# A change to a kernel

A Trainium2 kernel in raw Bass. Each change is traced through the code before it is run; then its result is given, and at the end why.

## The inputs

From the reference program:

~~~python
kernel_name = 'mk_conv_preact_d1_conv_nchw192_ee3bb5'
~~~

The reference program's inputs, by name, type and shape:

~~~text
x: float32 [8, 192, 128, 128]
L0_conv_Wi: float32 [64, 192]
L0_conv_bi: float32 [64]
L0_conv_W_ih: float32 [192, 64]
L0_conv_W_hh: float32 [192, 64]
L0_conv_b_ih: float32 [192]
L0_conv_b_hh: float32 [192]
L0_conv_Wo: float32 [192, 64]
L0_conv_bo: float32 [192]
~~~

## The kernel

This version passes the check below. Parts that the changes do not touch are left out, as marked.

~~~python
import concourse.bass as bass
from concourse import mybir
from contextlib import ExitStack
def gru_scan_2d_kernel(nc: bass.Bass, x, wi_t, bi, w_ih_t, w_hh_t, b_ih, b_hh, wo_t, bo,
                       avg_part, sel_low, sel_high_a, sel_high_b, out):
    fp32 = mybir.dt.float32
    ALU = mybir.AluOpType
    ACT = mybir.ActivationFunctionType
    B, C, HH, WW = x.shape
    D = wi_t.shape[1]
    P = 128
    EPS = 1e-5
    PX = HH * WW
    PAIRS = B // 2
    T = WW
    N2 = 2 * HH
    HALF = WW // 2
    TILE = 512
    ROWS = TILE // WW
    TILES = PX // TILE
    XW = 3 * TILE
    BW = 16
    NB = WW // BW
    CLOW = P
    CHIGH = C - CLOW
    SPART = C * PX // P
    CHUNK = 768
    CPI = SPART // CHUNK
    CHUNKS = 2 * CPI
    BNF = CHUNK // 2
    NSTAT = 2 * CPI
    PRO = SPART // XW
    N_WEIGHT_LOADS = 6 + 2 * (7 + 3 * 4)
    WSLOTS = 9
    PSLOTS = 4
    SXS = 6
    XPS = 3
    XFS = 3
    TSLOTS = 14
    EDGE = 32
# ... lines 41 to 44 left out
    seq_next = nc.dram_tensor("seq_next", [P, NB, HH, BW], fp32).ap()
    ident_dram = nc.dram_tensor("ident_dram", [D, D], fp32).ap()
    hsum_last = [nc.dram_tensor(f"hsum_last{i}", [P, NB, HH, BW], fp32).ap() for i in range(2)]
    S_GROUPS, S_MEANS, S_CHANNELS, S_DEVIATION, S_WEIGHTS, S_BIAS = (64, 65), 66, 67, 68, 69, 70
    PROJECT_FROM = 71
# ... lines 50 to 52 left out
    UNITS = 3 * TILES
    finish_tile_of = [j if k == 0 else TILES - 1 - j for j in range(TILES // 2) for k in range(2)]
    ACT_UNITS_UNTIL = 66
    unit_at = {t: t - 3 for t in range(3, ACT_UNITS_UNTIL)}
    N_ACT = len(unit_at)
    N_DVE = UNITS - N_ACT
# ... lines 59 to 69 left out
    SQUARES = (64, 32, 16, 0)
# ... lines 71 to 73 left out
    def square_pieces(k):
        p = SQUARES[k]
        q = SQUARES[k - 1] if k else HH
        pieces = [(slice(p // BW, q // BW), slice(p, HH))]
        if k:
            pieces.append((slice(q // BW, NB), slice(p, q)))
        return pieces
    PIECES = sum(len(square_pieces(k)) for k in range(3))
    BORDER = [(slice(1, NB), slice(8, 16)), (slice(0, 1), slice(16, HH)), (slice(0, 1), slice(0, 16)),
              (slice(1, NB), slice(0, 8))]
    BORDER_STEPS = [(120, 124), (T, 120), (T, T), (T, T)]
    FIRST_BORDER_AT = 125
# ... lines 86 to 92 left out
    CLEARS = len(clear_at) + len(BORDER)
    ctx = ExitStack()
    with ctx:
        def sb(name, shape, dt=fp32):
            return ctx.enter_context(nc.sbuf_tensor(name, shape, dt))
        def sem(name):
            return ctx.enter_context(nc.semaphore(name))
        seq = sb("seq", [P, NB, HH, BW])
        hsum = sb("hsum", [P, NB, HH, BW])
        work = sb("work", [P, WSLOTS * XW])
        ident = sb("ident", [P, D])
        ones = sb("ones", [P, 1])
        bn = sb("bn", [P, 2, NSTAT * 6])
        h = sb("h", [P, 2, 2, N2])
        r = sb("r", [P, 2, N2])
        z = sb("z", [P, 2, N2])
        v = sb("v", [P, 2, N2])
        wi_low = sb("wi_low", [P, D])
        wi_high = sb("wi_high", [P, P])
        wa = sb("wa", [P, D])
        wb = sb("wb", [P, D])
        wc = sb("wc", [P, P])
        wh = sb("wh", [P, 3, D])
        wx = sb("wx", [P, 3, D])
        wo_a = sb("wo_a", [P, P])
        wo_b = sb("wo_b", [P, P])
        wo_c = sb("wo_c", [P, P])
        s_avg = sb("s_avg", [P, P])
        s_low = sb("s_low", [P, P])
        s_ha = sb("s_ha", [P, P])
        s_hb = sb("s_hb", [P, P])
        bih = sb("bih", [P, 3])
        bhh = sb("bhh", [P, 3])
        brz = sb("brz", [P, 2])
        bi2 = sb("bi2", [P, 1])
        bo_low = sb("bo_low", [P, 1])
        bo_high = sb("bo_high", [P, 1])
        bo_unit = sb("bo_unit", [P, 2])
        mv = sb("mv", [P, 2, 2])
        sm = sb("sm", [P, 12, 3])
        bseq = sb("bseq", [P, 1])
        x0 = work[:, :].rearrange("p (s k n) -> p s k n", s=WSLOTS, k=3)
        sx = work[:, 0:XPS * XW].rearrange("p (s n) -> p s n", s=SXS)
        xp = work[:, 0:XPS * XW].rearrange("p (s k n) -> p s k n", s=XPS, k=3)
        xf = work[:, XPS * XW:(XPS + XFS) * XW].rearrange("p (s k n) -> p s k n", s=XFS, k=3)
        at = (XPS + XFS) * XW
        hs = work[:, at:at + 4 * TILE].rearrange("p (s b r w) -> p s b r w", s=2, b=NB, r=2 * ROWS)
        at += 4 * TILE
        stage = work[:, at:at + 4 * TILE].rearrange("p (s b r w) -> p s b r w", s=2, b=NB, r=2 * ROWS)
        assert (HH - EDGE) * BW == XW
        xe = [xp[:, s] for s in range(XPS)]
        xe += [seq[:, b, EDGE:HH, :].rearrange("p r w -> p (r w)").rearrange("p (k n) -> p k n", k=3)
               for b in reversed(range(NB))]
        xe += [xf[:, s] for s in range(XFS)]
        assert len(xe) == TSLOTS
        last_read = [max(T - 1 - BW // 2 * b, T - 1 - EDGE // 2) for b in reversed(range(NB))]
        xe_at = {}
        for s in range(XPS):
            xe_at.setdefault(s, []).append(s)
        for s, step in enumerate(last_read):
            if step < T - 1:
                xe_at.setdefault(step + 2 + (s if step + 2 + s < T and s < 6 else 0), []).append(XPS + s)
        bank = [ctx.enter_context(nc.psum_tensor(f"bank{i}", [P, TILE], fp32)) for i in range(8)]
        rx_ps = [bank[0], bank[3]]
        hn_ps = [bank[1], bank[4]]
        z_ps = [bank[2], bank[5]]
        fin_ps = [bank[0:3], bank[3:6]]
        proj_ps = bank[6:8]
        next_ps = bank[6]
        unit_ps = bank[7]
        stat_ps = bank[6]
        w_loaded = sem("w_loaded")
        w_zeroed = sem("w_zeroed")
        w_ready = sem("w_ready")
        pro_loaded = [sem(f"pro_loaded{i}") for i in range(PSLOTS)]
        pro_used = [sem(f"pro_used{i}") for i in range(PSLOTS)]
        x0_loaded = [sem(f"x0_loaded{i}") for i in range(WSLOTS)]
        x0_used = sem("x0_used")
        seq_written = sem("seq_written")
        sx_loaded = [sem(f"sx_loaded{i}") for i in range(SXS)]
        sx_used = sem("sx_used")
        xp_loaded = [sem(f"xp_loaded{i}") for i in range(XPS)]
        xp_used = sem("xp_used")
        high_ready = sem("high_ready")
        straight_ready = sem("straight_ready")
        staged = sem("staged")
        stage_stored = [sem(f"stage_stored{i}") for i in range(2)]
        seq_fetched = sem("seq_fetched")
        border_fetched = [sem(f"border_fetched{i}") for i in range(4)]
        hsum_dumped = [sem(f"hsum_dumped{i}") for i in range(3)]
        border_dumped = [sem(f"border_dumped{i}") for i in range(4)]
        hsum_cleared = sem("hsum_cleared")
        hs_loaded = [sem(f"hs_loaded{i}") for i in range(2)]
        xf_loaded = [sem(f"xf_loaded{i}") for i in range(XFS)]
        xf_stored = [sem(f"xf_stored{i}") for i in range(XFS)]
        unit_ready = sem("unit_ready")
        unit_begun = sem("unit_begun")
        ident_zeroed = sem("ident_zeroed")
        ident_written = sem("ident_written")
        ident_loaded = sem("ident_loaded")
        unit_added = sem("unit_added")
        unit_finished = sem("unit_finished")
        xe_loaded = [sem(f"xe_loaded{i}") for i in range(TSLOTS)]
        xe_stored = [sem(f"xe_stored{i}") for i in range(TSLOTS)]
        fin_ready = sem("fin_ready")
        x_finished = sem("x_finished")
        stat_dve = sem("stat_dve")
        stat_pe = sem("stat_pe")
        stat_sd = sem("stat_sd")
        x_rn_ready = [sem(f"x_rn_ready{c}") for c in range(2)]
        x_z_ready = [sem(f"x_z_ready{c}") for c in range(2)]
        pre_r = [sem(f"pre_r{c}") for c in range(2)]
        pre_n = [sem(f"pre_n{c}") for c in range(2)]
        pre_z = [sem(f"pre_z{c}") for c in range(2)]
        r_ready = [sem(f"r_ready{c}") for c in range(2)]
        z_ready = [sem(f"z_ready{c}") for c in range(2)]
        n_ready = [sem(f"n_ready{c}") for c in range(2)]
        t1_ready = [sem(f"t1_ready{c}") for c in range(2)]
        t2_ready = [sem(f"t2_ready{c}") for c in range(2)]
        u_ready = [sem(f"u_ready{c}") for c in range(2)]
        h_ready = [sem(f"h_ready{c}") for c in range(2)]
        v_ready = [sem(f"v_ready{c}") for c in range(2)]
        h_added = [sem(f"h_added{c}") for c in range(2)]
        NSD = 17
        NSP = 3
        def state_before(g, t):
            return (T + 1) * g + t + 1
        def units_by_act(g, u):
            return N_ACT * (g - 1) + min(u, N_ACT)
        def units_by_dve(g, u):
            return N_DVE * (g - 1) + max(u - N_ACT, 0)
# ... lines 224 to 236 left out
        def as_pair(buf, c):
            return buf.rearrange("p (s d) -> p s d", d=2) if c == 0 else buf.rearrange("p (d b w) -> p d b w", d=2, b=NB)
        def rows_of(i):
            first = ROWS * i
            if first < HALF:
                return slice(2 * first, 2 * (first + ROWS) - 1, 2)
            top = 2 * (T - 1 - first) + 1
            low = top - 2 * ROWS
            return slice(top, low if low >= 0 else None, -2)
        def rows_among_eight(i):
            return slice(0, 2 * ROWS - 1, 2) if ROWS * i < HALF else slice(2 * ROWS - 1, None, -2)
        def eight_rows(q):
            return slice(2 * ROWS * q, 2 * ROWS * (q + 1))
        def columns(rows, side):
            v = rows.rearrange("p b r (w s) -> p r b w s", s=2)
            return v[:, :, :, :, 0] if side == 0 else v[:, :, ::-1, ::-1, 1]
        def natural(ps, side):
            return ps.rearrange("p (r s b w) -> p r s b w", r=ROWS, s=2, b=NB)[:, :, side]
        def blocked(ps, side):
            return ps.rearrange("p (b r w s) -> p r b w s", b=NB, r=ROWS, s=2)[:, :, :, :, side]
        def half(tile, side):
            rows = tile.rearrange("p (r w) -> p r w", r=ROWS)
            rows = rows[:, :, 0:HALF] if side == 0 else rows[:, :, WW - 1:HALF - 1:-1]
            return rows.rearrange("p r (b w) -> p r b w", b=NB)
        LOW = slice(0, D)
        HIGH = slice(D, P)
        def image_lanes(a, n):
            return (LOW, HIGH)[a], (LOW, HIGH)[1 - a if 3 * n < N_ACT else a]
        def unit_bias(u):
            return bo_high[:, 0:1] if u % 3 == 2 else bo_unit[:, u % 3:u % 3 + 1]
# ... lines 267 to 269 left out
            def load_x(tile, pair, i, loaded):
                px = slice(i * TILE, (i + 1) * TILE)
                images = slice(2 * pair, 2 * pair + 2)
                sp.dma_start(tile[:, 0:2, :], x_px[images, 0:CLOW, px].rearrange("b c n -> c b n")).then_inc(loaded, 16)
                for k in range(2):
                    sp.dma_start(tile[k * D:(k + 1) * D, 2, :], x_px[2 * pair + k, CLOW:C, px]).then_inc(loaded, 16)
            def load_chunk(pair, n):
                k = CHUNKS * (pair - 1) + n
                if n >= SXS:
                    sp.wait_ge(sx_used, k - SXS + 1)
                elif pair == 1:
                    sp.wait_ge(x0_used, 3 * WSLOTS + XPS)
                else:
                    sp.wait_ge(xp_used, TILES * (pair - 1))
                src = x_flat[2 * pair + n % 2, :, n // 2 * CHUNK:(n // 2 + 1) * CHUNK]
                sp.dma_start(sx[:, k % SXS, :], src).then_inc(sx_loaded[k % SXS], 16)
            def load_next_x(pair, m):
                k = TILES * (pair - 1) + m
                if m < XPS:
                    sp.wait_ge(sx_used, CHUNKS * pair)
                else:
                    sp.wait_ge(xp_used, k - XPS + 1)
                load_x(xp[:, k % XPS], pair, project_tile[m], xp_loaded[k % XPS])
            def store_seq(pair, q):
                k = TILES // 2 * (pair - 1) + q
                sp.wait_ge(staged, 2 * (k + 1))
                rows = eight_rows(TILES // 2 - 1 - q)
                sp.dma_start(seq_next[:, :, rows, :], stage[:, k % 2]).then_inc(stage_stored[k % 2], 16)
            def fetch_seq(g, k):
                for c in range(2):
                    sp.wait_ge(x_z_ready[c], T * g + grown_at[k] + 1)
                stored = TILES // 2 * g + TILES // 2 - SQUARES[k] // (2 * ROWS)
                for a in range(2):
                    sp.wait_ge(stage_stored[a], 16 * ((stored + 1 - a) // 2))
                for blocks, rows in square_pieces(k):
                    sp.dma_start(seq[:, blocks, rows, :], seq_next[:, blocks, rows, :]).then_inc(seq_fetched, 16)
            def dump_hsum(g, k):
                for c in range(2):
                    sp.wait_ge(h_added[c], T * g + grown_at[k] + 1)
                for blocks, rows in square_pieces(k):
                    sp.dma_start(hsum_last[g % 2][:, blocks, rows, :], hsum[:, blocks, rows, :])\
                      .then_inc(hsum_dumped[k], 16)
            def fetch_border(g, i):
                for c in range(2):
                    sp.wait_ge(x_z_ready[c], T * g + BORDER_STEPS[i][c])
                stored = TILES // 2 * (g + 1) - (i == 0)
                for a in range(2):
                    sp.wait_ge(stage_stored[a], 16 * ((stored + 1 - a) // 2))
                blocks, rows = BORDER[i]
                sp.dma_start(seq[:, blocks, rows, :], seq_next[:, blocks, rows, :]).then_inc(border_fetched[i], 16)
            def dump_border(g, i):
                for c in range(2):
                    sp.wait_ge(h_added[c], T * g + BORDER_STEPS[i][c])
                blocks, rows = BORDER[i]
                sp.dma_start(hsum_last[g % 2][:, blocks, rows, :], hsum[:, blocks, rows, :])\
                  .then_inc(border_dumped[i], 16)
            def load_hsum(g, q):
                k = TILES // 2 * (g - 1) + q
                if q == 0:
                    for a in range(3):
                        sp.wait_ge(hsum_dumped[a], 16 * len(square_pieces(a)) * g)
                    for i in range(4):
                        sp.wait_ge(border_dumped[i], 16 * g)
                if k >= 2:
                    sp.wait_ge(unit_ready, 6 * (k - 1))
                sp.dma_start(hs[:, k % 2], hsum_last[(g - 1) % 2][:, :, eight_rows(q), :]).then_inc(hs_loaded[k % 2], 16)
            def load_x_again(g, n):
                k = TILES * (g - 1) + n
                if k >= XFS:
                    sp.wait_ge(xf_stored[k % XFS], 32 * (k // XFS))
                i = finish_tile_of[n]
                px = slice(i * TILE, (i + 1) * TILE)
                for a in range(2):
                    src = x_px[2 * (g - 1) + a, :, px].rearrange("(k c) n -> c k n", k=3)
                    sp.dma_start(xf[image_lanes(a, n)[1], k % XFS], src).then_inc(xf_loaded[k % XFS], 16)
            def store_out(g, n):
                k = TILES * (g - 1) + n
                s = k % XFS
                sp.wait_ge(unit_added, units_by_act(g, 3 * (n + 1)))
                if units_by_dve(g, 3 * (n + 1)):
                    sp.wait_ge(unit_finished, units_by_dve(g, 3 * (n + 1)))
                i = finish_tile_of[n]
                px = slice(i * TILE, (i + 1) * TILE)
                for a in range(2):
                    dst = out_px[2 * (g - 1) + a, :, px].rearrange("(k c) n -> c k n", k=3)
                    sp.dma_start(dst, xf[image_lanes(a, n)[0], s]).then_inc(xf_stored[s], 16)
# ... lines 356 to 420 left out
        def _(pool):
            for weight in (wi_high, wo_a, wo_b):
                pool.memset(weight[:], 0.0)
            pool.memset(wo_c[:], 0.0).then_inc(w_zeroed, 1)
            pool.memset(ident[:], 0.0)
            pool.memset(ones[:], 1.0).then_inc(ident_zeroed, 1)
            for b in range(NB):
                pool.memset(hsum[:, b], 0.0).then_inc(hsum_cleared, 1)
            def clear(blocks, rows):
                pool.memset(hsum[:, blocks, rows, :], 0.0).then_inc(hsum_cleared, 1)
            def clear_border(g, i):
                pool.wait_ge(border_dumped[i], 16 * g)
                clear(*BORDER[i])
            def make_v(g, t, c):
                pool.wait_ge(z_ready[c], T * g + t + 1)
                pool.tensor_tensor(v[:, c, :], z[:, c, :], h[:, c, (t + 1) % 2, :], ALU.mult).then_inc(v_ready[c], 1)
            def add_h(g, t, c):
                pool.wait_ge(h_ready[c], state_before(g, t + 1))
                if T * g + t + c > 0:
                    pool.wait_ge(h_added[1 - c], T * g + t + c)
                px = pair_of(hsum, c, t)
                pool.tensor_tensor(px, px, as_pair(h[:, c, t % 2, :], c), ALU.add).then_inc(h_added[c], 1)
            for g in range(PAIRS):
                make_v(g, 0, 0)
# ... lines 445 to 471 left out
        def _(act):
            act.wait_ge(w_zeroed, 1)
            def load(dst, src):
                act.dma_start(dst, src).then_inc(w_loaded, 16)
            bo_col = bo.rearrange("(c o) -> c o", o=1)
            bi_col = bi.rearrange("(c o) -> c o", o=1)
# ... lines 478 to 482 left out
            load(s_ha[:, :], sel_high_a)
            load(s_hb[:, :], sel_high_b)
            load(bo_low[:, :], bo_col[0:CLOW, :])
            for k in range(2):
                half = slice(k * D, (k + 1) * D)
                other = slice((1 - k) * D, (2 - k) * D)
                load(wi_high[half, other], wi_t[CLOW:C, :])
                load(wo_c[half, half], wo_t[:, CLOW:C])
                load((wo_a, wo_b)[k][half, :], wo_t[:, 0:CLOW])
                load(bi2[half, :], bi_col)
                load(bo_high[half, :], bo_col[CLOW:C, :])
                for unit in range(2):
                    load(bo_unit[half, unit:unit + 1], bo_col[unit * D:(unit + 1) * D, :])
                for gate in range(3):
                    of = slice(gate * D, (gate + 1) * D)
                    load(wx[half, gate, :], w_ih_t[:, of])
                    load(wh[half, gate, :], w_hh_t[:, of])
                    load(bih[half, gate:gate + 1], b_ih_col[of, :])
                    load(bhh[half, gate:gate + 1], b_hh_col[of, :])
            act.wait_ge(ident_zeroed, 1)
            act.dma_start(ident_dram, ident[LOW, :]).then_inc(ident_written, 16)
            act.wait_ge(ident_written, 16)
            diagonal = ident_dram.rearrange("a b -> (a b)")[0:D * D:D + 1].rearrange("(a o) -> a o", o=1)
            act.dma_start(diagonal, ones[LOW, :], allow_slow_non_contiguous=True).then_inc(ident_written, 16)
            act.wait_ge(ident_written, 32)
            for lanes in (LOW, HIGH):
                act.dma_start(ident[lanes, :], ident_dram).then_inc(ident_loaded, 16)
            def deviation(g):
                act.wait_ge(stat_dve, NSD * g + 6)
                act.activation(sm[:, 1, :], sm[:, 0, :], ACT.Sqrt).then_inc(stat_sd, 1)
                act.preload_act_table(ACT.Sigmoid)
            def project_first():
                act.wait_ge(stat_dve, NSD)
                for i in range(TILES):
                    act.wait_ge(x0_used, i + 1)
                    ps = proj_ps[i % 2][:, :].rearrange("p (b r w) -> p b r w", b=NB, r=ROWS)
                    act.activation(seq[:, :, rows_of(i), :], ps, ACT.Identity, bias=bseq[:, 0:1])\
                       .then_inc(seq_written, 1)
            def project_next(pair, m):
                k = TILES * (pair - 1) + m
                s = k // 2 % 2
                act.wait_ge(xp_used, k + 1)
                if m % 2 == 0 and k >= 4:
                    act.wait_ge(stage_stored[s], 16 * (k // 4))
                ps = next_ps[:, :].rearrange("p (b r w) -> p b r w", b=NB, r=ROWS)
                act.activation(stage[:, s, :, rows_among_eight(project_tile[m]), :], ps, ACT.Identity,
                               bias=bseq[:, 0:1]).then_inc(staged, 1)
            def add_bias(g, u):
                k = TILES * (g - 1) + u // 3
                act.wait_ge(unit_ready, UNITS * (g - 1) + u + 1)
                act.activation(xf[:, k % XFS, u % 3, :], unit_ps[:, :], ACT.Identity, bias=unit_bias(u))\
                   .then_inc(unit_added, 1)
            def gate_r(g, t, c):
                act.wait_ge(pre_r[c], T * g + t + 1)
                act.activation(r[:, c, :], rx_ps[c][:, 0:N2], ACT.Sigmoid, bias=brz[:, 0:1]).then_inc(r_ready[c], 1)
            def gate_z(g, t, c):
                act.wait_ge(pre_z[c], T * g + t + 1)
                act.activation(z[:, c, :], z_ps[c][:, 0:N2], ACT.Sigmoid, bias=brz[:, 1:2]).then_inc(z_ready[c], 1)
            def gate_n(g, t, c):
                act.wait_ge(t2_ready[c], T * g + t + 1)
                before = r[:, 0, :] if c == 0 else rx_ps[1][:, N2:2 * N2]
                act.activation(hn_ps[c][:, 0:N2], before, ACT.Tanh, bias=bih[:, 2:3]).then_inc(n_ready[c], 1)
            def scan(g):
                for t in range(T):
                    gate_r(g, t, 0)
                    gate_z(g, t, 0)
                    gate_r(g, t, 1)
                    gate_n(g, t, 0)
                    gate_z(g, t, 1)
                    gate_n(g, t, 1)
                    if g > 0 and t in unit_at and unit_at[t] < N_ACT:
                        add_bias(g, unit_at[t])
                    if g + 1 < PAIRS and t == S_DEVIATION:
                        deviation(g + 1)
                    if g + 1 < PAIRS and t in project_ends:
                        project_next(g + 1, project_ends[t])
            def store_last(i):
                s = i % TSLOTS
                act.wait_ge(x_finished, i + 1)
                px = slice(i * TILE, (i + 1) * TILE)
                images = slice(2 * (PAIRS - 1), 2 * PAIRS)
                act.dma_start(out_px[images, 0:CLOW, px].rearrange("b c n -> c b n"), xe[s][:, 0:2, :])\
                   .then_inc(xe_stored[s], 16)
                for k in range(2):
                    act.dma_start(out_px[2 * (PAIRS - 1) + k, CLOW:C, px], xe[s][k * D:(k + 1) * D, 2, :])\
                       .then_inc(xe_stored[s], 16)
            deviation(0)
            project_first()
            for g in range(PAIRS):
                scan(g)
            for i in range(TILES):
                store_last(i)
            for s in range(TSLOTS):
                act.wait_ge(xe_stored[s], 48 * ((TILES + TSLOTS - 1 - s) // TSLOTS))
        @block.tensor
        def _(pe):
            pe.wait_ge(w_loaded, 16 * N_WEIGHT_LOADS)
            def group_means(g):
                pe.wait_ge(stat_dve, NSD * g + 2)
                pe.matmul(stat_ps[:, 0:2], s_avg[:, :], mv[:, :, 0], start=True, stop=True).then_inc(stat_pe, 1)
            def channel_stats(g):
                pe.wait_ge(stat_dve, NSD * g + 5)
                pe.matmul(stat_ps[:, 8:10], s_low[:, :], mv[:, 0, :], start=True, stop=True)
                pe.matmul(stat_ps[:, 10:12], s_low[:, :], mv[:, 1, :], start=True, stop=True)
                pe.matmul(stat_ps[:, 12:14], s_ha[:, :], mv[:, 0, :], start=True, stop=False)
                pe.matmul(stat_ps[:, 12:14], s_hb[:, :], mv[:, 1, :], start=False, stop=True).then_inc(stat_pe, 1)
            def mean_bias(g):
                pe.wait_ge(stat_dve, NSD * g + 13)
                pe.matmul(stat_ps[:, 16:17], wi_high[:, :], sm[:, 8, 2:3], start=True, stop=False,
                          skip_group_check=True)
                pe.matmul(stat_ps[HIGH, 16:17], wi_low[:, :], sm[:, 8, 0:1], start=False, stop=True,
                          skip_group_check=True)
                pe.matmul(stat_ps[LOW, 16:17], wi_low[:, :], sm[:, 8, 1:2], start=False, stop=True,
                          skip_group_check=True).then_inc(stat_pe, 1)
            def project_first():
                pe.wait_ge(stat_dve, NSD)
                for i in range(TILES):
                    s = i % WSLOTS
                    pe.wait_ge(x0_loaded[s], 48 * (i // WSLOTS + 1))
                    if i >= 2:
                        pe.wait_ge(seq_written, i - 1)
                    ps = proj_ps[i % 2][:, :]
                    for side in range(2):
                        pe.matmul(blocked(ps, side), wc[:, :], half(x0[:, s, 2, :], side), start=side == 0, stop=False,
                                  skip_group_check=True)
                    for side in range(2):
                        pe.matmul(blocked(ps, side)[HIGH], wa[:, :], half(x0[:, s, 0, :], side), start=False, stop=True,
                                  skip_group_check=True)
                        last = pe.matmul(blocked(ps, side)[LOW], wb[:, :], half(x0[:, s, 1, :], side), start=False,
                                         stop=True, skip_group_check=True)
                    last.then_inc(x0_used, 1)
            def project_high(pair, m, side):
                k = TILES * (pair - 1) + m
                tile = xp[:, k % XPS, 2, :]
                if side == 0:
                    pe.wait_ge(stat_dve, NSD * (pair + 1))
                    pe.wait_ge(xp_loaded[k % XPS], 48 * (k // XPS + 1))
                    if k > 0:
                        pe.wait_ge(staged, k)
                pe.matmul(blocked(next_ps[HIGH], side), wc[LOW, HIGH], half(tile[LOW], side), start=side == 0,
                          stop=False, skip_group_check=True)
                last = pe.matmul(blocked(next_ps[LOW], side), wc[HIGH, LOW], half(tile[HIGH], side), start=side == 0,
                                 stop=False, skip_group_check=True)
                if side == 1:
                    last.then_inc(high_ready, 1)
            def project_straight(pair, m, side):
                k = TILES * (pair - 1) + m
                if side == 0:
                    pe.wait_ge(high_ready, k + 1)
                pe.matmul(blocked(next_ps[HIGH], side), wa[HIGH, :], half(xp[HIGH, k % XPS, 0, :], side), start=False,
                          stop=False, skip_group_check=True)
                last = pe.matmul(blocked(next_ps[LOW], side), wb[LOW, :], half(xp[LOW, k % XPS, 1, :], side),
                                 start=False, stop=False, skip_group_check=True)
                if side == 1:
                    last.then_inc(straight_ready, 1)
            def project_crossed(pair, m, side):
                k = TILES * (pair - 1) + m
                if side == 0:
                    pe.wait_ge(straight_ready, k + 1)
                pe.matmul(blocked(next_ps[HIGH], side), wa[LOW, :], half(xp[LOW, k % XPS, 0, :], side), start=False,
                          stop=True, skip_group_check=True)
                last = pe.matmul(blocked(next_ps[LOW], side), wb[HIGH, :], half(xp[HIGH, k % XPS, 1, :], side),
                                 start=False, stop=True, skip_group_check=True)
                if side == 1:
                    last.then_inc(xp_used, 1)
            def unit_begins(g, u):
                k = TILES // 2 * (g - 1) + u // 6
                pe.wait_ge(hs_loaded[k % 2], 16 * (k // 2 + 1))
                if units_by_act(g, u):
                    pe.wait_ge(unit_added, units_by_act(g, u))
                if units_by_dve(g, u):
                    pe.wait_ge(unit_finished, units_by_dve(g, u))
            def sums(g, u, side):
                k = TILES // 2 * (g - 1) + u // 6
                return columns(hs[:, k % 2, :, rows_among_eight(finish_tile_of[u // 3]), :], side)
            def unit_x_half(g, u, side):
                if side == 0:
                    unit_begins(g, u)
                px = unit_x(g, u, side)
                pe.matmul(natural(unit_ps[HIGH], side), ident[LOW, :], px[LOW], start=side == 0, stop=False,
                          skip_group_check=True)
                last = pe.matmul(natural(unit_ps[LOW], side), ident[HIGH, :], px[HIGH], start=side == 0,
                                 stop=False, skip_group_check=True)
                if side == 1:
                    last.then_inc(unit_begun, 1)
            def unit_half(g, u, side):
                first = u >= N_ACT
                if side == 0:
                    if first:
                        unit_begins(g, u)
                    else:
                        pe.wait_ge(unit_begun, units_by_act(g, u) + 1)
                px = sums(g, u, side)
                weights = (wo_c, wo_c) if u % 3 == 2 else (wo_a, wo_b)
                pe.matmul(natural(unit_ps[LOW], side), weights[0][LOW, HIGH if u % 3 == 1 else LOW], px[LOW],
                          start=first and side == 0, stop=True, skip_group_check=True)
                last = pe.matmul(natural(unit_ps[HIGH], side), weights[1][HIGH, LOW if u % 3 == 0 else HIGH], px[HIGH],
                                 start=first and side == 0, stop=True, skip_group_check=True)
                if side == 1:
                    last.then_inc(unit_ready, 1)
            def unit_x(g, u, side):
                k = TILES * (g - 1) + u // 3
                pe.wait_ge(xf_loaded[k % XFS], 32 * (k // XFS + 1))
                return natural(xf[:, k % XFS, u % 3, :], side)
            def x_part(ps, gate, c, t, start):
                px = pair_of(seq, c, t)
                pe.matmul(as_pair(ps[LOW, :], c), wx[HIGH, gate, :], px[HIGH], start=start, stop=False,
                          skip_group_check=True)
                return pe.matmul(as_pair(ps[HIGH, :], c), wx[LOW, gate, :], px[LOW], start=start, stop=False,
                                 skip_group_check=True)
            def x_z(g, t, c):
                if T * g + t > 0:
                    pe.wait_ge(z_ready[c], T * g + t)
                x_part(z_ps[c][:, 0:N2], 1, c, t, True).then_inc(x_z_ready[c], 1)
            def x_r(g, t, c):
                if T * g + t > 0:
                    pe.wait_ge(t2_ready[0] if c == 0 else n_ready[1], T * g + t)
                x_part(rx_ps[c][:, 0:N2], 0, c, t, True)
            def x_n(g, t, c):
                x_part(rx_ps[c][:, N2:2 * N2], 2, c, t, False).then_inc(x_rn_ready[c], 1)
            def h_part(ps, gate, t, c, start):
                state = h[:, c, (t + 1) % 2, :]
                pe.matmul(ps[LOW, 0:N2], wh[LOW, gate, :], state[LOW], start=start, stop=True, skip_group_check=True)
                return pe.matmul(ps[HIGH, 0:N2], wh[HIGH, gate, :], state[HIGH], start=start, stop=True,
                                 skip_group_check=True)
            def h_r(g, t, c):
                pe.wait_ge(x_rn_ready[c], T * g + t + 1)
                pe.wait_ge(h_ready[c], state_before(g, t))
                h_part(rx_ps[c], 0, t, c, False).then_inc(pre_r[c], 1)
            def h_n(g, t, c):
                h_part(hn_ps[c], 2, t, c, True).then_inc(pre_n[c], 1)
            def add_t1(g, t):
                pe.wait_ge(t1_ready[1], T * g + t + 1)
                pe.matmul(rx_ps[1][LOW, N2:2 * N2], ident[LOW, :], r[LOW, 1, :], start=False, stop=True,
                          skip_group_check=True)
                pe.matmul(rx_ps[1][HIGH, N2:2 * N2], ident[HIGH, :], r[HIGH, 1, :], start=False, stop=True,
                          skip_group_check=True).then_inc(t2_ready[1], 1)
            def h_z(g, t, c):
                pe.wait_ge(x_z_ready[c], T * g + t + 1)
                h_part(z_ps[c], 1, t, c, False).then_inc(pre_z[c], 1)
            def scan(g):
                if g == 0:
                    pe.wait_ge(seq_written, TILES)
                    pe.wait_ge(ident_loaded, 32)
                else:
                    pe.wait_ge(seq_fetched, 16 * PIECES * g)
                    for i in (1, 2):
                        pe.wait_ge(border_fetched[i], 16 * g)
                x_r(g, 0, 0)
                x_n(g, 0, 0)
                x_z(g, 0, 0)
                for t in range(T):
                    u = unit_at[t] if g > 0 and t in unit_at else None
                    m = project_at[t] if g + 1 < PAIRS and t in project_at else None
                    ends = project_ends[t] if g + 1 < PAIRS and t in project_ends and m is None else None
                    beside_state = u is not None and u < N_ACT
                    beside_input = u is not None and m is None
                    h_r(g, t, 0)
                    if g > 0 and t == 0:
                        for i in (0, 3):
                            pe.wait_ge(border_fetched[i], 16 * g)
                    x_r(g, t, 1)
                    h_n(g, t, 0)
                    x_n(g, t, 1)
                    h_z(g, t, 0)
                    x_z(g, t, 1)
                    h_r(g, t, 1)
                    if m is not None:
                        project_high(g + 1, m, 0)
                    if ends is not None:
                        project_crossed(g + 1, ends, 0)
                    if beside_state:
                        unit_x_half(g, u, 0)
                    h_n(g, t, 1)
                    if m is not None:
                        project_high(g + 1, m, 1)
                    if ends is not None:
                        project_crossed(g + 1, ends, 1)
                    if beside_state:
                        unit_x_half(g, u, 1)
                    if t + 1 < T:
                        x_r(g, t + 1, 0)
                    h_z(g, t, 1)
                    if t + 1 < T:
                        x_n(g, t + 1, 0)
                    if m is not None:
                        project_straight(g + 1, m, 0)
                    if beside_input:
                        unit_half(g, u, 0)
                    add_t1(g, t)
                    if t + 1 < T:
                        x_z(g, t + 1, 0)
                    if m is not None:
                        project_straight(g + 1, m, 1)
                    if beside_input:
                        unit_half(g, u, 1)
                    if u is not None and not beside_input:
                        for side in range(2):
                            unit_half(g, u, side)
                    if m is not None and t in project_ends:
                        for side in range(2):
                            project_crossed(g + 1, m, side)
                    if g + 1 < PAIRS:
                        if t == S_MEANS:
                            group_means(g + 1)
                        if t == S_CHANNELS:
                            channel_stats(g + 1)
                        if t == S_BIAS:
                            mean_bias(g + 1)
            def finish_last():
                for c in range(2):
                    pe.wait_ge(h_added[c], T * PAIRS)
                for i in range(TILES):
                    s = i % 2
                    if i >= 2:
                        pe.wait_ge(x_finished, i - 1)
                    for k, wo in enumerate((wo_a, wo_b, wo_c)):
                        for side in range(2):
                            last = pe.matmul(natural(fin_ps[s][k][:, :], side), wo[:, :],
                                             columns(hsum[:, :, rows_of(i), :], side), start=side == 0, stop=True,
                                             skip_group_check=True)
                    last.then_inc(fin_ready, 1)
            group_means(0)
            channel_stats(0)
            mean_bias(0)
            pe.wait_ge(w_ready, 4)
            project_first()
            for g in range(PAIRS):
                scan(g)
            finish_last()
        @block.vector
        def _(dve):
            def weights_prepared():
                dve.wait_ge(w_loaded, 16 * N_WEIGHT_LOADS)
                dve.tensor_tensor(brz[:, 0:2], bih[:, 0:2], bhh[:, 0:2], ALU.add).then_inc(w_ready, 1)
                dve.tensor_scalar(wo_a[:, :], wo_a[:, :], 0.25, None, ALU.mult).then_inc(w_ready, 1)
                dve.tensor_scalar(wo_b[:, :], wo_b[:, :], 0.25, None, ALU.mult).then_inc(w_ready, 1)
                dve.tensor_scalar(wo_c[:, :], wo_c[:, :], 0.25, None, ALU.mult).then_inc(w_ready, 1)
            def half_chunk_stats(pair, n, k):
                c = CHUNKS * (pair - 1) + n
                if k == 0:
                    dve.wait_ge(sx_loaded[c % SXS], 16 * (c // SXS + 1))
                to = 12 * (n // 2) + 6 * k
                ins = dve.bn_stats(bn[:, n % 2, to:to + 6], sx[:, c % SXS, k * BNF:(k + 1) * BNF])
                if k == 1:
                    ins.then_inc(sx_used, 1)
            def make_t1(g, t, c):
                k = T * g + t
                dve.wait_ge(r_ready[c], k + 1)
                dve.wait_ge(pre_n[c], k + 1)
                dve.scalar_tensor_tensor(out=r[:, c, :], in0=hn_ps[c][:, 0:N2], scalar=bhh[:, 2:3], in1=r[:, c, :],
                                         op0=ALU.add, op1=ALU.mult).then_inc(t1_ready[c], 1)
            def make_t2(g, t):
                dve.wait_ge(t1_ready[0], T * g + t + 1)
                dve.tensor_tensor(r[:, 0, :], rx_ps[0][:, N2:2 * N2], r[:, 0, :], ALU.add).then_inc(t2_ready[0], 1)
            def make_u(g, t, c):
                dve.wait_ge(n_ready[c], T * g + t + 1)
                dve.wait_ge(z_ready[c], T * g + t + 1)
                dve.scalar_tensor_tensor(out=hn_ps[c][:, N2:2 * N2], in0=z[:, c, :], scalar=1.0, in1=hn_ps[c][:, 0:N2],
                                         op0=ALU.subtract, op1=ALU.mult).then_inc(u_ready[c], 1)
            def make_h(g, t, c):
                k = T * g + t
                dve.wait_ge(u_ready[c], k + 1)
                dve.wait_ge(v_ready[c], k + 1)
                if k >= 2:
                    dve.wait_ge(h_added[c], k - 1)
                dve.tensor_tensor(h[:, c, t % 2, :], v[:, c, :], hn_ps[c][:, N2:2 * N2], ALU.subtract)\
                   .then_inc(h_ready[c], 1)
            def add_x(g, u, k):
                tile = TILES * (g - 1) + u // 3
                of = u % 3
                if k == 0:
                    dve.wait_ge(unit_ready, UNITS * (g - 1) + u + 1)
                    dve.wait_ge(xf_loaded[tile % XFS], 32 * (tile // XFS + 1))
                px = slice(k * TILE // 2, (k + 1) * TILE // 2)
                to = xf[:, tile % XFS, of, px]
                ins = dve.scalar_tensor_tensor(out=to, in0=unit_ps[:, px], scalar=unit_bias(u), in1=to,
                                               op0=ALU.add, op1=ALU.add)
                if k == 1:
                    ins.then_inc(unit_finished, 1)
            def scan(g):
                for c in range(2):
                    if g > 0:
                        dve.wait_ge(h_added[c], T * g)
                    dve.memset(h[:, c, 1, :], 0.0).then_inc(h_ready[c], 1)
                for t in range(T):
                    stats = g + 1 < PAIRS and t < CHUNKS
                    make_t1(g, t, 0)
                    make_t2(g, t)
                    if stats:
                        half_chunk_stats(g + 1, t, 0)
                    if g > 0 and t - 1 in unit_at and unit_at[t - 1] >= N_ACT:
                        add_x(g, unit_at[t - 1], 1)
                    make_t1(g, t, 1)
                    make_u(g, t, 0)
                    make_h(g, t, 0)
                    if stats:
                        half_chunk_stats(g + 1, t, 1)
                    make_u(g, t, 1)
                    make_h(g, t, 1)
                    if g > 0 and t in unit_at and unit_at[t] >= N_ACT:
                        add_x(g, unit_at[t], 0)
                    if g + 1 < PAIRS:
                        if t in S_GROUPS:
                            stats_of_groups(g + 1, S_GROUPS.index(t))
                        if t == S_MEANS:
                            mean_squares(g + 1)
                        if t == S_CHANNELS:
                            channel_variance(g + 1)
                        if t == S_WEIGHTS:
                            scaled_weights(g + 1)
                        if t == S_BIAS:
                            seq_bias(g + 1)
            def stat_done(g, k):
                dve.wait_ge(stat_dve, NSD * g + k)
            def stats_of_groups(g, a):
                if g > 0:
                    dve.wait_ge(sx_used, CHUNKS * g)
                dve.bn_aggr(mv[:, a, :], bn[:, a, :]).then_inc(stat_dve, 1)
            def mean_squares(g):
                stat_done(g, 2)
                dve.wait_ge(stat_pe, NSP * g + 1)
                dve.tensor_tensor(sm[:, 2, 0:2], mv[:, :, 0], stat_ps[:, 0:2], ALU.subtract).then_inc(stat_dve, 1)
                stat_done(g, 3)
                dve.tensor_tensor(sm[:, 3, 0:2], sm[:, 2, 0:2], sm[:, 2, 0:2], ALU.mult).then_inc(stat_dve, 1)
                stat_done(g, 4)
                dve.tensor_tensor(mv[:, :, 1], mv[:, :, 1], sm[:, 3, 0:2], ALU.add).then_inc(stat_dve, 1)
            def channel_variance(g):
                dve.wait_ge(stat_pe, NSP * g + 2)
                chan = stat_ps[:, 8:14].rearrange("p (i k) -> p i k", k=2)
                dve.tensor_scalar(sm[:, 0, :], chan[:, :, 1], EPS, None, ALU.add).then_inc(stat_dve, 1)
                dve.tensor_copy(sm[:, 4, :], chan[:, :, 0]).then_inc(stat_dve, 1)
            def scaled_weights(g):
# ... lines 916 to 921 left out
                stat_done(g, 10)
                dve.tensor_scalar(sm[:, 10, :], sm[:, 7, :], -0.5, 1.5, ALU.mult, ALU.add).then_inc(stat_dve, 1)
                stat_done(g, 11)
                dve.tensor_tensor(sm[:, 11, :], sm[:, 5, :], sm[:, 10, :], ALU.mult).then_inc(stat_dve, 1)
# ... lines 926 to 931 left out
            def seq_bias(g):
                dve.wait_ge(stat_pe, NSP * g + 3)
                dve.tensor_tensor(bseq[:, :], stat_ps[:, 16:17], bi2[:, :], ALU.add).then_inc(stat_dve, 1)
            def finish_last():
                for i in range(TILES):
                    s = i % TSLOTS
                    dve.wait_ge(fin_ready, i + 1)
                    dve.wait_ge(xe_loaded[s], 48 * (i // TSLOTS + 1))
                    for k in range(3):
                        ins = dve.scalar_tensor_tensor(
                            out=xe[s][:, k, :], in0=fin_ps[i % 2][k][:, :],
                            scalar=(bo_low if k < 2 else bo_high)[:, 0:1], in1=xe[s][:, k, :],
                            op0=ALU.add, op1=ALU.add)
                    ins.then_inc(x_finished, 1)
            per = XW // BNF
# ... lines 947 to 966 left out
def kernel(x, L0_conv_Wi, L0_conv_bi, L0_conv_W_ih, L0_conv_W_hh, L0_conv_b_ih, L0_conv_b_hh, L0_conv_Wo, L0_conv_bo):
# ... lines 968 to 993 left out
    }
    nc = bacc.Bacc("TRN2", target_bir_lowering=False, num_devices=1)
    args = [nc.dram_tensor(name, a.shape, mybir.dt.from_np(a.dtype), kind="ExternalInput").ap()
            for name, a in arrays.items()]
    out = nc.dram_tensor("out", arrays["x"].shape, mybir.dt.float32, kind="ExternalOutput").ap()
# ... lines 999 to 1001 left out
~~~

## The check

Each version is built for the chip and then run in the instruction-level simulator with its race detector on. The run must end, and the outputs must be finite and agree with the reference within bounds. A version can fail by a data race, a semaphore race, a deadlock, NaN or inf, wrong values, a read of memory that it has not written, or a refusal by the build. The simulator fills memory that was never written with NaN and refuses most reads of bytes that still belong to an earlier tile.

## Change 1, to the kernel above

~~~diff
--- before.py
+++ after.py
@@ -156,6 +156,9 @@
         rx_ps = [bank[0], bank[3]]
         hn_ps = [bank[1], bank[4]]
         z_ps = [bank[2], bank[5]]
+        xn_ps = [rx_ps[0][:, N2:2 * N2], hn_ps[1][:, N2:2 * N2]]
+        n_ps = [hn_ps[0][:, 0:N2], z_ps[1][:, N2:2 * N2]]
+        u_ps = [hn_ps[0][:, N2:2 * N2], z_ps[1][:, N2:2 * N2]]
         fin_ps = [bank[0:3], bank[3:6]]
         proj_ps = bank[6:8]
         next_ps = bank[6]
@@ -540,8 +543,8 @@
                 act.activation(z[:, c, :], z_ps[c][:, 0:N2], ACT.Sigmoid, bias=brz[:, 1:2]).then_inc(z_ready[c], 1)
             def gate_n(g, t, c):
                 act.wait_ge(t2_ready[c], T * g + t + 1)
-                before = r[:, 0, :] if c == 0 else rx_ps[1][:, N2:2 * N2]
-                act.activation(hn_ps[c][:, 0:N2], before, ACT.Tanh, bias=bih[:, 2:3]).then_inc(n_ready[c], 1)
+                before = r[:, 0, :] if c == 0 else xn_ps[1]
+                act.activation(n_ps[c], before, ACT.Tanh, bias=bih[:, 2:3]).then_inc(n_ready[c], 1)
             def scan(g):
                 for t in range(T):
                     gate_r(g, t, 0)
@@ -693,29 +696,32 @@
             def x_z(g, t, c):
                 if T * g + t > 0:
                     pe.wait_ge(z_ready[c], T * g + t)
+                if c == 1 and t > 0:
+                    pe.wait_ge(h_ready[1], state_before(g, t))
                 x_part(z_ps[c][:, 0:N2], 1, c, t, True).then_inc(x_z_ready[c], 1)
             def x_r(g, t, c):
                 if T * g + t > 0:
-                    pe.wait_ge(t2_ready[0] if c == 0 else n_ready[1], T * g + t)
+                    pe.wait_ge(t2_ready[0] if c == 0 else r_ready[1], T * g + t)
                 x_part(rx_ps[c][:, 0:N2], 0, c, t, True)
             def x_n(g, t, c):
-                x_part(rx_ps[c][:, N2:2 * N2], 2, c, t, False).then_inc(x_rn_ready[c], 1)
+                if c == 1 and T * g + t > 0:
+                    pe.wait_ge(n_ready[1], T * g + t)
+                x_part(xn_ps[c], 2, c, t, c == 1).then_inc(x_rn_ready[c], 1)
             def h_part(ps, gate, t, c, start):
                 state = h[:, c, (t + 1) % 2, :]
                 pe.matmul(ps[LOW, 0:N2], wh[LOW, gate, :], state[LOW], start=start, stop=True, skip_group_check=True)
                 return pe.matmul(ps[HIGH, 0:N2], wh[HIGH, gate, :], state[HIGH], start=start, stop=True,
                                  skip_group_check=True)
             def h_r(g, t, c):
+                pe.wait_ge(h_ready[c], state_before(g, t))
                 pe.wait_ge(x_rn_ready[c], T * g + t + 1)
-                pe.wait_ge(h_ready[c], state_before(g, t))
                 h_part(rx_ps[c], 0, t, c, False).then_inc(pre_r[c], 1)
             def h_n(g, t, c):
-                h_part(hn_ps[c], 2, t, c, True).then_inc(pre_n[c], 1)
+                h_part(hn_ps[c], 2, t, c, c == 0).then_inc(pre_n[c], 1)
             def add_t1(g, t):
                 pe.wait_ge(t1_ready[1], T * g + t + 1)
-                pe.matmul(rx_ps[1][LOW, N2:2 * N2], ident[LOW, :], r[LOW, 1, :], start=False, stop=True,
-                          skip_group_check=True)
-                pe.matmul(rx_ps[1][HIGH, N2:2 * N2], ident[HIGH, :], r[HIGH, 1, :], start=False, stop=True,
+                pe.matmul(xn_ps[1][LOW], ident[LOW, :], r[LOW, 1, :], start=False, stop=True, skip_group_check=True)
+                pe.matmul(xn_ps[1][HIGH], ident[HIGH, :], r[HIGH, 1, :], start=False, stop=True,
                           skip_group_check=True).then_inc(t2_ready[1], 1)
             def h_z(g, t, c):
                 pe.wait_ge(x_z_ready[c], T * g + t + 1)
@@ -745,8 +751,8 @@
                     h_n(g, t, 0)
                     x_n(g, t, 1)
                     h_z(g, t, 0)
+                    h_r(g, t, 1)
                     x_z(g, t, 1)
-                    h_r(g, t, 1)
                     if m is not None:
                         project_high(g + 1, m, 0)
                     if ends is not None:
@@ -834,11 +840,10 @@
                                          op0=ALU.add, op1=ALU.mult).then_inc(t1_ready[c], 1)
             def make_t2(g, t):
                 dve.wait_ge(t1_ready[0], T * g + t + 1)
-                dve.tensor_tensor(r[:, 0, :], rx_ps[0][:, N2:2 * N2], r[:, 0, :], ALU.add).then_inc(t2_ready[0], 1)
+                dve.tensor_tensor(r[:, 0, :], xn_ps[0], r[:, 0, :], ALU.add).then_inc(t2_ready[0], 1)
             def make_u(g, t, c):
                 dve.wait_ge(n_ready[c], T * g + t + 1)
-                dve.wait_ge(z_ready[c], T * g + t + 1)
-                dve.scalar_tensor_tensor(out=hn_ps[c][:, N2:2 * N2], in0=z[:, c, :], scalar=1.0, in1=hn_ps[c][:, 0:N2],
+                dve.scalar_tensor_tensor(out=u_ps[c], in0=z[:, c, :], scalar=1.0, in1=n_ps[c],
                                          op0=ALU.subtract, op1=ALU.mult).then_inc(u_ready[c], 1)
             def make_h(g, t, c):
                 k = T * g + t
@@ -846,7 +851,7 @@
                 dve.wait_ge(v_ready[c], k + 1)
                 if k >= 2:
                     dve.wait_ge(h_added[c], k - 1)
-                dve.tensor_tensor(h[:, c, t % 2, :], v[:, c, :], hn_ps[c][:, N2:2 * N2], ALU.subtract)\
+                dve.tensor_tensor(h[:, c, t % 2, :], v[:, c, :], u_ps[c], ALU.subtract)\
                    .then_inc(h_ready[c], 1)
             def add_x(g, u, k):
                 tile = TILES * (g - 1) + u // 3
~~~

### Trace

1. The diff, hunk by hunk, with `N2 = 2 * HH` and two halves per 512-column bank.
 - New names. `xn_ps` is bank0 right half / bank4 right half. `n_ps` is bank1 left / bank5 right. `u_ps` is bank1 right / bank5 right.
 - `gate_n`: chain 1 reads bank4 right (was bank3 right) and writes bank5 right (was bank4 left).
 - `x_z`: chain 1 gains a wait on `h_ready[1]` for t > 0.
 - `x_r`: chain 1 waits on `r_ready[1]` instead of `n_ready[1]`.
 - `x_n`: chain 1 gains a wait on `n_ready[1]`, targets bank4 right, and has `start=True`.
 - `h_r`: its two waits are swapped. `h_n`: `start` is now `c == 0`.
 - `add_t1`: target is bank4 right.
 - Scan loop on PE: `h_r(g, t, 1)` now precedes `x_z(g, t, 1)`.
 - `make_t2`: new name, same bytes. `make_u`: loses the `z_ready[c]` wait and uses `u_ps`/`n_ps`. `make_h` reads `u_ps[c]`.

2. Chain 0 addresses. `xn_ps[0]`, `n_ps[0]` and `u_ps[0]` are exactly the old slices. `x_n` for c=0 passes `start` = `c == 1` = False, as before, and `h_n` for c=0 passes True, as before. Only the missing `z_ready` wait is new for chain 0; step 9 takes it.

3. Bank3. It now holds only the r pre-activation. At g=0, t=0 `x_r` has no wait and starts the bank. `h_r` accumulates with `start=False` onto set bits, then `gate_r` reads after `pre_r[1]` = 1. At t=1, `x_r` waits `r_ready[1]` >= 1, which means `gate_r(0,0,1)` has completed its read. Does any other engine touch bank3 in the scan? The old reader of the right half, `gate_n`, has moved away, and `make_t1` reads `hn_ps`. So `r_ready[1]` covers the only foreign access.

4. Bank4 accumulation bits. The order on PE in one step is `x_n(t,1)`, then `h_n(t,1)`, then `add_t1(t)`. `x_n` emits one matmul to `ps[LOW, :]` and one to `ps[HIGH, :]`, each `start=True`. The Trainium skill's PSUM page says such a matmul clears the whole 2 KiB bank over the quadrants it writes, so LOW clears quadrants 0-1 and HIGH 2-3, without touching each other. The right-half bits are then set and the left-half bits are clear. Does `h_n` with `start=False` add onto the previous step's data? Its left-half columns have clear bits, so it overwrites; no matmul between sets them. `add_t1` with `start=False` finds the right-half bits set and adds t1 onto the x part. At t=0 of the first pass the same order applies, so uninitialised data is never added. The arithmetic matches the old one.

5. Bank4 between engines. In step t, DVE `make_t1` reads the left half after `pre_n[1]`; `add_t1` on PE waits `t1_ready[1]`; ACT `gate_n` reads the right half after `t2_ready[1]`. PE's next write is `x_n(t+1,1)`, with `n_ready[1]` >= T*g+t+1, exactly the count after `gate_n(t,1)`. With t=1, g=0 that is 1; with g=1, t=0 it is T, after the last step of g=0. `h_n` then follows on the same engine. DVE writes nothing there now. No pair of engines is left open.

6. Bank5 between PE and the n/u values. Could `x_z(t+1,1)` write while DVE still uses bank5 right? `x_z` waits `h_ready[1]` >= `state_before(g, t+1)` = (T+1)g+t+2. Counts: the memset of g gives (T+1)g+1, and `make_h` of step t gives (T+1)g+t+2. So `make_h(t,1)`, the last reader of u, is done. At t=0 there is no such explicit wait, and for g=1 bank5 right was used at t=T-1 of g=0. The moved order answers: `h_r(g, 0, 1)` now comes earlier on PE and waits `h_ready[1]` >= (T+1)g+1, the count of the memset, which sits behind `make_h(T-1,1)` on DVE. The boundary is closed.

7. Bank5 between ACT and PE, ACT and DVE. `gate_z(t,1)` waits `pre_z[1]`, incremented by the last `h_z` matmul; `gate_n(t,1)` follows on ACT, so PE is finished with bank5 for this step. PE returns only by step 6. `make_u(t,1)` waits `n_ready[1]`, so the n write has landed. The old u of t-1 cannot be overwritten too early: `gate_n(t,1)` comes after `gate_z(t,1)`, which rests on `h_z(t,1)`, issued after a wait on the h state of t-1. The bits in bank5 left are set by `x_z` and used by `h_z`; no start lies between them, and the engine writes on the right change no bits.

8. `make_u` for c=1 writes u onto the very bytes of n. Is an in-place elementwise op safe? Input and output have the same address and order, fp32, with one PSUM tensor input (`n_ps`) beside SBUF `z`. `make_t1` already writes `r` over itself in the same manner. No other reader needs n after `make_u`; `n_ready` is otherwise used by `x_n`, which concerns bank4. Operand rules hold: ScalarE and VectorE may access PSUM, 4-byte dtype, aligned.

9. The removed `dve.wait_ge(z_ready[c], ...)`. Who orders `z` before `make_u`? ACT issues `gate_r 0, gate_z 0, gate_r 1, gate_n 0, gate_z 1, gate_n 1`, so z of each chain precedes the n of that chain. `make_u` waits `n_ready[c]`, carried by `gate_n`'s completion. The skill calls the ScalarE queue strict FIFO, and says an update attached to an engine instruction fires on its completion; it does not spell out that an earlier ACTIVATE's write has landed by then. The kernel leans on that form on DVE (`add_x` with k=0 has no increment, and `unit_finished` comes from k=1). For ACT the question rests on the detector treating that engine alike. Bank5 uses it too: `gate_z(t,1)`'s read before `make_u(t,1)`'s write. This is the remaining weak place. The wait for `v_ready` in `make_h` does follow `z_ready` but comes after `make_u`.

10. z overwritten early? `gate_z(t+1,c)` needs `h_z(t+1,c)`, hence the h of t, hence `make_u(t,c)` done and `v_ready` taken. Closed.

11. Deadlock from the reorder. `h_r(t,1)` waits for `make_h(t-1,1)`, which needs `gate_z(t-1,1)`, `gate_n(t-1,1)` and pool's v: all fed by PE work of t-1 (`h_z`, `add_t1`), already issued. Nothing there needs `x_z(t,1)`. `x_n(t,1)`'s wait for `n_ready[1]` of t-1 likewise. `h_z(t,1)` comes after `x_z`. Pool's loop is left out, but its waits and counts are unchanged.

12. Reads of `seq`. `fetch_seq` and `fetch_border` take `x_z_ready` as a sign that a step's reads are over. `x_z(t,1)` is still issued after `x_r` and `x_n` of its step, so the sign keeps its meaning. `pair_of` is left out, but unchanged.

13. `r[:, 1]`: `gate_r(t+1,1)` waits `pre_r[1]` from `h_r(t+1,1)`, behind `add_t1(t)` on PE, which is the last reader of r. Matmul completion is in program order, so the looser `x_r` wait does no harm.

14. `finish_last` reuses banks 3 to 5 after `h_added` reaches T*PAIRS for both chains, which is beyond the last `make_h` and therefore the last u, n, z and r reads.

15. Weighing. No wrong sum, cycle or open bank was found. The riskiest new access is `make_u` reading `z` and writing bank5 without `z_ready`; it is held by `gate_z` preceding `gate_n` on ACT and `dve.wait_ge(n_ready[c], T * g + t + 1)`. The next is bank5 at the pair boundary, held by `h_r(g, t, 1)` before `x_z(g, t, 1)`. A pass is the likely result; if not, a data race over z.

Verdict before the run: it passes the check (chance of passing: 88 in 100).

### Result

The version passed the check. It also gave the right result on a Trainium2 chip.

## Why change 1 passed

A near version failed with a data race:

~~~text
PsumBankConflict: PSUM bank conflict (core 0): PE WRITE(bank3) and the earlier Activation READ(bank3) both use PSUM bank 3, partitions 0-31, and nothing orders them: the earlier instruction is Activation instruction #87 and engine PE is only synchronized with Activation instructions through #85.
Prior Instruction I-7546 : ACT Activation wait:S[t2_ready1]>=1 out=[dt.float32@bank4_set:[[512, 128], [1, 256]]] in=[dt.float32@bank3_set+256:[[512, 128], [1, 256]], dt.float32@bih_set+2:[[3, 128], [1, 1]], 1, 0] func=ActivationFunctionType.Tanh  update:S[n_ready1]++1
[cut]
~~~

From that version to this one (the hunks that bear on the fault; 3 others are left out):

~~~diff
--- before.py
+++ after.py
@@ -157,4 +157,7 @@
         hn_ps = [bank[1], bank[4]]
         z_ps = [bank[2], bank[5]]
+        xn_ps = [rx_ps[0][:, N2:2 * N2], hn_ps[1][:, N2:2 * N2]]
+        n_ps = [hn_ps[0][:, 0:N2], z_ps[1][:, N2:2 * N2]]
+        u_ps = [hn_ps[0][:, N2:2 * N2], z_ps[1][:, N2:2 * N2]]
         fin_ps = [bank[0:3], bank[3:6]]
         proj_ps = bank[6:8]
@@ -541,6 +544,6 @@
             def gate_n(g, t, c):
                 act.wait_ge(t2_ready[c], T * g + t + 1)
-                before = r[:, 0, :] if c == 0 else rx_ps[1][:, N2:2 * N2]
-                act.activation(hn_ps[c][:, 0:N2], before, ACT.Tanh, bias=bih[:, 2:3]).then_inc(n_ready[c], 1)
+                before = r[:, 0, :] if c == 0 else xn_ps[1]
+                act.activation(n_ps[c], before, ACT.Tanh, bias=bih[:, 2:3]).then_inc(n_ready[c], 1)
             def scan(g):
                 for t in range(T):
@@ -694,13 +697,15 @@
                 if T * g + t > 0:
                     pe.wait_ge(z_ready[c], T * g + t)
+                if c == 1 and t > 0:
+                    pe.wait_ge(h_ready[1], state_before(g, t))
                 x_part(z_ps[c][:, 0:N2], 1, c, t, True).then_inc(x_z_ready[c], 1)
             def x_r(g, t, c):
                 if T * g + t > 0:
-                    pe.wait_ge(t2_ready[c], T * g + t)
+                    pe.wait_ge(t2_ready[0] if c == 0 else r_ready[1], T * g + t)
                 x_part(rx_ps[c][:, 0:N2], 0, c, t, True)
             def x_n(g, t, c):
                 if c == 1 and T * g + t > 0:
                     pe.wait_ge(n_ready[1], T * g + t)
-                x_part(rx_ps[c][:, N2:2 * N2], 2, c, t, False).then_inc(x_rn_ready[c], 1)
+                x_part(xn_ps[c], 2, c, t, c == 1).then_inc(x_rn_ready[c], 1)
             def h_part(ps, gate, t, c, start):
                 state = h[:, c, (t + 1) % 2, :]
@@ -713,10 +718,9 @@
                 h_part(rx_ps[c], 0, t, c, False).then_inc(pre_r[c], 1)
             def h_n(g, t, c):
-                h_part(hn_ps[c], 2, t, c, True).then_inc(pre_n[c], 1)
+                h_part(hn_ps[c], 2, t, c, c == 0).then_inc(pre_n[c], 1)
             def add_t1(g, t):
                 pe.wait_ge(t1_ready[1], T * g + t + 1)
-                pe.matmul(rx_ps[1][LOW, N2:2 * N2], ident[LOW, :], r[LOW, 1, :], start=False, stop=True,
-                          skip_group_check=True)
-                pe.matmul(rx_ps[1][HIGH, N2:2 * N2], ident[HIGH, :], r[HIGH, 1, :], start=False, stop=True,
+                pe.matmul(xn_ps[1][LOW], ident[LOW, :], r[LOW, 1, :], start=False, stop=True, skip_group_check=True)
+                pe.matmul(xn_ps[1][HIGH], ident[HIGH, :], r[HIGH, 1, :], start=False, stop=True,
                           skip_group_check=True).then_inc(t2_ready[1], 1)
             def h_z(g, t, c):
~~~

The easiest place to break is chain 1's `x_r`, which writes bank 3 for the next step. In the near version it waited on `t2_ready[1]`, which PE itself raises in `add_t1`. That count only lets `gate_n` start; it does not say that `gate_n` has read `rx_ps[1][:, N2:2 * N2]`.

The message shows this: the Activation waiting on `t2_ready1`, reading `bank3_set+256` and updating `n_ready1`, is #87, while PE is synchronized only through #85. The PE write is `x_r` of step 1: it is the only PE write to bank 3 between `add_t1` of step 0, which releases that Activation, and the `n_ready[1]` wait in `x_n` of step 1.

Here the n part of chain 1 lives in `xn_ps[1]`, the right half of bank 4. Bank 3's only ACT reader in the scan is `gate_r`, so `r_ready[1], T * g + t` is the exact release. Bank 4 is guarded by `n_ready[1]`, now ahead of its first write of the step, and by the `t1_ready[1]` wait in `add_t1`. Bank 5 is guarded by `h_ready[1]` in `x_z`, and at t = 0 by `h_r` issued earlier.

The deciding rule, two engines on one bank and quadrant must be ordered whatever the columns, comes from the message and the Trainium skill's PSUM page. That page's clear of the whole bank by `start=True` also explains why `h_n` may use False.

The trace in hindsight. Step 3 decided it: it named `gate_n` as the reader that had left bank 3 and `r_ready[1]` as covering the only foreign access. Steps 5 to 7 closed banks 4 and 5. Step 2 overstates when it calls the missing `z_ready` wait the only new thing for chain 0: the swapped waits in `h_r`, named in step 1, apply to chain 0 too, and are harmless because both still precede the matmuls. Step 6 is thin at the pair boundary: besides standing behind `make_h` on DVE, the `memset` follows `dve.wait_ge(h_added[c], T * g)`, which is the completion wait. The pass settles step 9's doubt for the checker: `n_ready[c]` covers the earlier `gate_z`, in line with the message's "synchronized with Activation instructions through #85". The separate chip run gave the right result, but it is no proof of that order on every run. Steps 11 and 12 touch left-out code (Pool's loop, `pair_of`) only as unchanged.

To carry over. When a value moves to another PSUM bank and a wait is loosened, list every access to the old and new bank by other engines, reads and writes, whichever columns they use, and check that the new wait covers the last access's completion rather than the event that lets that access start.
